# A change to a kernel

A Trainium2 kernel in raw Bass. Each change is traced through the code before it is run; then its result is given, and at the end why.

## The inputs

The reference program's inputs, by name, type and shape:

~~~text
x: float32 [64, 64, 256]
ctx_1024: float32 [64, 256, 256]
mask_BxS2_bf1: bool [64, 256]
L0_xattn_Wq: float32 [256, 256]
L0_xattn_bq: float32 [256]
L0_xattn_Wk: float32 [256, 256]
L0_xattn_bk: float32 [256]
L0_xattn_Wv: float32 [256, 256]
L0_xattn_bv: float32 [256]
L0_xattn_Wo: float32 [256, 256]
L0_xattn_bo: float32 [256]
L0_attn_w_qkv: float32 [256, 768]
L0_attn_proj_matrix: float32 [16, 16, 64]
L0_attn_w_out: float32 [256, 256]
L0_attn_b_out: float32 [256]
L0_ffn_ln1_w: float32 [256]
L0_ffn_c_attn_w: float32 [256, 768]
L0_ffn_c_proj_w: float32 [256, 256]
L0_ffn_ln2_w: float32 [256]
L0_ffn_router_w: float32 [256, 8]
L0_ffn_w1: float32 [256, 4096]
L0_ffn_w2: float32 [4096, 256]
~~~

## The kernel

This version passes the check below. Parts that the changes do not touch are left out, as marked.

~~~python
from contextlib import ExitStack
import concourse.bass as bass
from concourse import mybir
import numpy as np
F32 = mybir.dt.float32
U32 = mybir.dt.uint32
BF16 = mybir.dt.bfloat16
U8 = mybir.dt.uint8
ALU = mybir.AluOpType
ACT = mybir.ActivationFunctionType
AX = mybir.AxisListType
P = 128
B, SQ, D = 64, 64, 256
SK = 256
NH, HD = 16, 16
C = D // P
NP_ = NH // 2
FEAT = 64
E, FF = 8, 512
FB = FF // P
TILES = B * SQ // P
SLOTS = 2
ITERS = TILES // SLOTS
TOP = 2
ROWS = TOP * B * SQ
BLOCKS = ROWS // P + E
XW = D + 4
# ... lines 28 to 49 stand in the diff
             + ["var3", "xn3", "kB", "vB", "s3A", "m3A", "d3A", "s3B", "m3B", "d3B", "sumA", "sumB", "r3", "o3", "x3"]
             + ["var4", "xn4", "lg", "top", "ix", "ixf", "oh", "dl", "gate", "rk", "meta"])
POOL_STEPS = ["rs1", "xb1", "rs2", "xb2", "rs0", "rs3", "rs4", "sum", "copy", "sent"]
EPE_STEPS = ["xT", "up", "hT", "down"]
# ... lines 54 to 62 stand in the diff
             ("kpB", "dve", "kpB"), ("qpA", "dve", "qpA"), ("qpB", "dve", "qpB"), ("kvA", "act", "kv"),
             ("kvB", "dve", "kv"), ("aoA", "dve", "ao"), ("aoB", "dve", "ao"), ("aT2", "act", "aT2"),
             ("w2", "dve", "x2")]
# ... lines 66 to 71 stand in the diff
    def __init__(self, name, sems, steps):
# ... lines 73 to 75 left out
    def tick(self, u, name):
        assert self.steps[self.at[u] % len(self.steps)] == name, (name, self.steps[self.at[u] % len(self.steps)])
        self.at[u] += 1
        return self.sems[u], 1
    def done(self, u, name, i, bank=None):
        count = self.steps.index(name)
        if bank is not None and engine_that_reads(bank) == self.name:
            count = max(count, freed_at(bank, self.steps))
        return self.sems[u], i * len(self.steps) + self.credits[u] + count + 1
    def done_before(self, u, name, i):
        return self.sems[u], i * len(self.steps) + self.credits[u] - len(self.steps) + self.steps.index(name) + 1
# ... lines 87 to 93 left out
def build(nc, x, ctxT, mask, wq, bq, wk, bk, wv, bv, wo, bo, wqkv, proj, wout, bout, ln1, wattn, wproj, ln2,
          router, w1, w2, ident_d, hmask_d, causal_d, iota_d, before_d, earlier_d, row_d, dst_d, sorted_d, base_d, result_d, out):
    with ExitStack() as ctx:
        def sb(name, shape, dt=F32):
            return ctx.enter_context(nc.sbuf_tensor(name, shape, dt))
        def per_slot(name, shape, dt=F32):
            return [sb(f"{name}_{u}", shape, dt) for u in range(SLOTS)]
# ... lines 101 to 107 stand in the diff
        Wqkv, Wattn = (sb(n, [P, C, 3 * D]) for n in ("Wqkv", "Wattn"))
        Wout, Wproj = (sb(n, [P, C, D]) for n in ("Wout", "Wproj"))
        PB = sb("PB", [P, C, 8 * FEAT])
        Wr = sb("Wr", [P, C, E])
        before = sb("before", [P, P], BF16)
        ones_b = sb("ones_b", [P, P], BF16)
        earlier = sb("earlier", [P, E, E])
        W1 = sb("W1", [P, C, E * FF])
        W2 = sb("W2", [P, E * FB, D])
        bqT, bkT, bvT, ln1T, ln2T = (sb(n, [P, C]) for n in ("bqT", "bkT", "bvT", "ln1T", "ln2T"))
        bo_b, bout_b = (sb(n, [P, D]) for n in ("bo_b", "bout_b"))
        mhalf = sb("mhalf", [P, 1])
        x_in = per_slot("x_in", [P, D])
        ctxs = per_slot("ctxs", [P, C, 2, SK])
        mraw = per_slot("mraw", [P, 2, SK], U8)
        madd = per_slot("madd", [P, 2, SK])
# ... lines 124 to 130 left out
        qs = per_slot("qs", [P, C, P])
        qB = per_slot("qB", [P, 4, C, 2, 2, SQ])
        kT = per_slot("kT", [P, C, 2, SK])
# ... lines 134 to 141 stand in the diff
        at = xn
        qk = [pb[u][2][:, :, :].rearrange("p b (c t) -> p (b c) t", t=P) for u in range(SLOTS)]
        VW = NP_ * 34 + 30
        v2 = per_slot("v2", [P, 2, VW])
        kvb = per_slot("kvb", [P, 2, VW])
        kB = per_slot("kB", [P, C, 2, 8, SQ])
# ... lines 148 to 154 stand in the diff
        sc = [pb[u][0][:, 1, :] for u in range(SLOTS)]
        pos = per_slot("pos", [P, TOP], U32)
        dst = per_slot("dst", [P, TOP])
        used = sb("used", [P, E])
        first = sb("first", [P, E])
# ... lines 160 to 164 left out
        pbf = [[pb[u][r][:, :, :].rearrange("p a b -> p (a b)") for r in range(3)] for u in range(SLOTS)]
        ring = [[ctx.enter_context(nc.psum_tensor(f"ring{r}_{u}", [P, 512], F32)) for r in range(RING)]
# ... lines 167 to 175 left out
        ye = [(x_in[u], xres[u])[h] for u, h in VS]
        where = [sb(f"where_{v}", [P, 1], U32) for v in range(ESLOTS)]
        yd = [half_of(kT[u][:, :, :, :].rearrange("p a b c -> p (a b c)"), h, TOP * D) for u, h in VS]
# ... lines 179 to 185 stand in the diff
        block_loaded = [sem(f"block_loaded{v}") for v in range(ESLOTS)]
        result_sent = [sem(f"result_sent{v}") for v in range(ESLOTS)]
        tile_loaded = [sem(f"tile_loaded{v}") for v in range(ESLOTS)]
        first_added = [sem(f"first_added{v}") for v in range(ESLOTS)]
        second_added = [sem(f"second_added{v}") for v in range(ESLOTS)]
# ... lines 191 to 197 left out
        zeroed = sem("zeroed")
        ones_set = sem("ones_set")
        x_loaded = [sem(f"x_loaded{u}") for u in range(SLOTS)]
        ctx_loaded = [sem(f"ctx_loaded{u}") for u in range(SLOTS)]
        mask_loaded = [sem(f"mask_loaded{u}") for u in range(SLOTS)]
# ... lines 203 to 207 left out
        pe_ = Progress("pe", [sem(f"pe_steps{u}") for u in range(SLOTS)], PE_STEPS)
        act_ = Progress("act", [sem(f"act_steps{u}") for u in range(SLOTS)], ACT_STEPS)
        dve_ = Progress("dve", [sem(f"dve_steps{u}") for u in range(SLOTS)], DVE_STEPS)
        pool_ = Progress("pool", [sem(f"pool_steps{u}") for u in range(SLOTS)], POOL_STEPS)
        engine_of = {"act": act_, "dve": dve_}
        def bank(u, name):
            return ring[u][GROUP_AT[name] % RING]
        def reader_of(name):
            return engine_of[engine_that_reads(name)]
        def bank_free(u, name, i):
            engine = reader_of(name)
            return engine.sems[u], i * len(engine.steps) + engine.credits[u] + freed_at(name, engine.steps) + 1
        CHAIN = 10 + 21
        ITERS_WRITTEN = 2
        def in_turn(engine, half):
            half(0, 0, None, None)
            with engine.Fori(0, ITERS - 1) as i:
                half(1, i, 0, i)
                half(0, i + 1, 1, i)
# ... lines 227 to 286 stand in the diff
                for v in range(ESLOTS):
                    sp.wait_ge(*edve_.done_before(v, "y", i))
                    sp.sem_inc(sp_wait_taken, 1)
                    sp.dma_start(xs[v], sorted_d[bass.ds((i * ESLOTS + v) * P, P), :]).then_inc(block_loaded[v], 16)
# ... lines 291 to 303 left out
        def _(pool):
# ... lines 305 to 319 left out
            for u in range(SLOTS):
                for b in range(2):
                    ones = v2[u][SQ * b:SQ * b + SQ, b, 0:NP_ * 34].rearrange("p (h w) -> p h w", w=17)[:, :, 16:17]
                    pool.memset(ones, 1.0).then_inc(zeroed, 1)
            for u in range(SLOTS):
# ... lines 325 to 331 stand in the diff
            def add_bias(u, i, n, src, bias):
                pool.tensor_tensor(xres[u][:, :], src[u][:, :], bias[:, :], ALU.add).then_inc(*pool_.tick(u, f"xb{n}"))
            def add_blocks(u, i):
                pool.tensor_tensor(xb[u][:, 0:D], xb[u][:, 0:D], xa[u][:, :], ALU.add).then_inc(*pool_.tick(u, "sum"))
# ... lines 336 to 349 left out
            def half(f, fi, s, si):
                def first(step, *args):
                    if f is not None:
                        step(f, fi, *args)
                def second(step, *args):
                    if s is not None:
                        step(s, si, *args)
# ... lines 357 to 362 left out
                first(rstd, 2)
# ... lines 364 to 369 stand in the diff
                    pool.wait_ge(*edve_.done(v, "y", i))
                    pool.sem_inc(pool_wait_taken, 1)
                    pool.indirect_dma_start(result_d, bass.IndirectOffsetOnAxis(ap=where[v][:, 0:1], axis=0), ye[v][:, :], None,
# ... lines 373 to 382 left out
        def _(pe):
            for u in range(SLOTS):
# ... lines 385 to 391 stand in the diff
                pe.wait_ge(*engine.done(u, step, i, bank=name))
                if reader_of(name) is not engine:
                    pe.wait_ge(*bank_free(u, name, i))
# ... lines 395 to 397 left out
            def features(u, name, col, w, w0, rhs, n):
                for c in range(C):
                    m = pe.matmul(bank(u, name)[:, col:col + n], w[:, c, w0:w0 + P], rhs(c),
                                  start=c == 0, stop=c == C - 1)
                return m
            def project_out(u, i, name, w, step, engine):
                pe.wait_ge(*engine.done(u, step, i, bank=name))
                if reader_of(name) is not engine:
                    pe.wait_ge(*bank_free(u, name, i))
# ... lines 407 to 428 stand in the diff
                pe.wait_ge(*act_.done(u, "xT1", i, bank="q1"))
                if reader_of("q1") is not act_:
                    pe.wait_ge(*bank_free(u, "q1", i))
# ... lines 432 to 578 left out
            def a_pair(u, i, p):
                if p + 2 < NP_:
                    a_scores(u, i, p + 2)
                a_probs_t(u, i, p)
                if p:
                    a_pv(u, i, p - 1)
            def half(f, fi, s, si):
                def first(step, *args):
                    if f is not None:
                        step(f, fi, *args)
# ... lines 589 to 597 stand in the diff
                first(a_q)
# ... lines 599 to 614 left out
                second(c_pv)
# ... lines 616 to 622 stand in the diff
                second(d_route)
# ... lines 624 to 626 left out
            pe.wait_ge(experts_in, 32)
            with pe.Fori(0, BLOCKS // ESLOTS) as i:
# ... lines 629 to 664 left out
                e3 = e_up(3)
# ... lines 666 to 672 left out
        def _(act):
            for u in range(SLOTS):
                act.sem_inc(act_.sems[u], act_.credits[u])
                act.sem_inc(stored[u], 16)
# ... lines 677 to 683 stand in the diff
                src = bank(u, name)
                if scale is None:
                    a = act.activation(dst[:, :, :].rearrange("p c t -> p (c t)"), src[:, 0:C * P], ACT.Copy)
                else:
# ... lines 688 to 703 stand in the diff
                act.wait_ge(*pe_.done(u, "q1", i))
                for c in range(C):
                    a = act.activation(qs[u][:, c, :], bank(u, "q1")[:, c * P:(c + 1) * P], ACT.Identity,
                                       bias=bqT[:, c:c + 1])
                a.then_inc(*act_.tick(u, "q1"))
                act.wait_ge(*act_.done(u, "q1", i))
# ... lines 710 to 716 stand in the diff
            def b_out_t(u, i):
# ... lines 718 to 722 left out
            def d_x_t(u, i):
                copy_out(u, i, "xT4", xT[u], ln2T)
            def d_store(u, i):
                act.wait_ge(*dve_.done(u, "gate", i))
# ... lines 727 to 737 stand in the diff
                act.activation(pT[u][p % 2][:, :, :].rearrange("p a b -> p (a b)"), bank(u, f"pT{p}")[:, :],
                               ACT.Copy).then_inc(*act_.tick(u, f"pT{p}"))
# ... lines 740 to 750 left out
            def b_kv(u, i):
                act.wait_ge(*pe_.done(u, "kvA", i))
                src = bank(u, "kvA")[:, :].rearrange("p (j b w) -> p b j w", j=4, b=2)
                dst = kvb[u][:, :, 0:4 * 34].rearrange("p b (j w) -> p b j w", w=34)
# ... lines 755 to 758 left out
            def c_q(u, i):
                act.wait_ge(*pe_.done(u, "qk3", i))
                act.activation(qk[u][:, :, :].rearrange("p c t -> p (c t)"), bank(u, "qk3")[:, :],
                               ACT.Copy).then_inc(*act_.tick(u, "qk3"))
                act.wait_ge(*act_.done(u, "qk3", i))
# ... lines 764 to 775 stand in the diff
                    act.activation(pT[u][n][:, :, :].rearrange("p a b -> p (a b)"), bank(u, name)[:, :],
                                   ACT.Copy).then_inc(*act_.tick(u, name))
            def d_gate(u, i):
                act.wait_ge(*dve_.done(u, "dl", i))
                act.activation(gt[u][:, 32:33], gt[u][:, 24:25], ACT.Exp).then_inc(*act_.tick(u, "eg"))
            def half(f, fi, s, si):
                def first(step, *args):
                    if f is not None:
                        step(f, fi, *args)
# ... lines 785 to 798 stand in the diff
                first(a_exp, 2)
# ... lines 800 to 812 left out
                first(a_exp, 7)
# ... lines 814 to 819 stand in the diff
                first(b_qk)
# ... lines 821 to 846 left out
        def _(dve):
            for u in range(SLOTS):
                dve.sem_inc(dve_.sems[u], dve_.credits[u])
                if u:
# ... lines 851 to 857 stand in the diff
            def link(u, i, ins):
                ins.then_inc(chain_links[u], 1)
                chained[u] += 1
                dve.wait_ge(chain_links[u], i * CHAIN + u * 3 * CHAIN + (chained[u] - 1) % CHAIN + 1)
# ... lines 862 to 867 left out
            def normalize(u, i, n, src, dst=xn):
                dve.wait_ge(*pool_.done(u, f"rs{n}", i))
                dve.tensor_scalar(dst[u][:, 0:D], src[:, 0:D], mv[u][:, 0:1], mv[u][:, 3:4], ALU.subtract,
                                  ALU.mult).then_inc(*dve_.tick(u, f"xn{n}"))
            def a_stats(u, i):
                dve.wait_ge(x_loaded[u], (i + 1) * 16)
                stats(u, i, 1, x_in[u])
# ... lines 875 to 888 stand in the diff
                dve.sem_inc(wait_taken, 1)
# ... lines 890 to 900 stand in the diff
                dve.wait_ge(*dve_.done(u, f"ri{p}", i))
# ... lines 902 to 937 left out
            def b_kv(u, i):
                dve.wait_ge(*pe_.done(u, "kvB", i))
                src = bank(u, "kvB")[:, :].rearrange("p (j b w) -> p b j w", j=4, b=2)
                dst = kvb[u][:, :, 4 * 34:8 * 34].rearrange("p b (j w) -> p b j w", w=34)
# ... lines 942 to 988 left out
            def c_keys(u, i):
                dve.wait_ge(*act_.done(u, "qk3", i))
# ... lines 991 to 997 stand in the diff
                src = bank(u, "v3")[:, :].rearrange("p (b j h d) -> p b j h d", b=2, j=NP_, h=2)
                dst = vB[u][:, :, 0:D].rearrange("p b (j h d) -> p b j h d", j=NP_, h=2)
# ... lines 1000 to 1003 left out
            def heads(ap):
                return ap.rearrange("p (h k) -> p h k", k=SQ)
            def c_max(u, i):
                for n, half in enumerate("AB"):
                    dve.wait_ge(*pe_.done(u, f"s3{half}", i))
                    dve.tensor_tensor(heads(pbf[u][n]), heads(bank(u, f"s3{half}")[:, :]),
# ... lines 1010 to 1020 stand in the diff
                    dve.wait_ge(*act_.done(u, f"e3{half}", i))
                    dve.tensor_reduce(su[u][:, 8 * n:8 * n + 8], heads(pbf[u][n]), AX.X,
                                      ALU.add).then_inc(*dve_.tick(u, f"sum{half}"))
                dve.wait_ge(*dve_.done(u, "sumB", i))
                dve.reciprocal(ri[u][:, :], su[u][:, :]).then_inc(*dve_.tick(u, "r3"))
# ... lines 1026 to 1038 left out
            def d_top(u, i):
                g = gt[u]
                dve.wait_ge(*pe_.done(u, "rt", i))
                dve.tensor_copy(g[:, 0:8], bank(u, "rt")[:, 0:E]).then_inc(*dve_.tick(u, "lg"))
                dve.wait_ge(*dve_.done(u, "lg", i))
                dve.sem_inc(wait_taken, 1)
                dve.max(g[:, 8:16], g[:, 0:8]).then_inc(*dve_.tick(u, "top"))
                dve.wait_ge(*dve_.done(u, "top", i))
                dve.sem_inc(wait_taken, 1)
                dve.max_index(gix[u][:, :], g[:, 8:16], g[:, 0:8]).then_inc(*dve_.tick(u, "ix"))
# ... lines 1049 to 1059 stand in the diff
                dve.wait_ge(*act_.done(u, "eg", i))
                link(u, i, dve.tensor_scalar(g[:, 33:34], g[:, 32:33], 1.0, None, ALU.add))
                link(u, i, dve.reciprocal(xb[u][:, D:D + 1], g[:, 33:34]))
                dve.tensor_tensor(xb[u][:, D + 1:D + 2], xb[u][:, D:D + 1], g[:, 32:33],
                                  ALU.mult).then_inc(*dve_.tick(u, "gate"))
            def d_place(u, i):
                s, r = sc[u], rk[u]
                end, over, over2, new, skip, ahead = (s[:, n * E:(n + 1) * E] for n in range(6))
                at_, hop = s[:, 48:64], s[:, 64:80]
# ... lines 1069 to 1071 left out
                dve.tensor_copy(r[:, :], bank(u, "rk")[:, 0:2 * TOP * E]).then_inc(*dve_.tick(u, "rk"))
# ... lines 1073 to 1087 left out
                dve.tensor_tensor(hop[:, 0:E], over, ahead, ALU.mult)
                link(u, i, dve.scalar_tensor_tensor(out=used[:, :], in0=new, scalar=-float(P), in1=end, op0=ALU.mult, op1=ALU.add))
                dve.tensor_reduce(hop[:, E:E + 1], new, AX.X, ALU.add)
# ... lines 1091 to 1097 stand in the diff
                dve.wait_ge(*pool_.done(u, "copy", i))
                for k in range(TOP):
# ... lines 1100 to 1106 left out
            def half(f, fi, s, si):
                def first(step, *args):
                    if f is not None:
                        step(f, fi, *args)
                def second(step, *args):
                    if s is not None:
                        step(s, si, *args)
# ... lines 1114 to 1149 left out
                second(d_top)
# ... lines 1151 to 1156 stand in the diff
                def e_hT(v):
# ... lines 1158 to 1182 left out
_INS = ["x", "ctx_1024", "mask_BxS2_bf1", "L0_xattn_Wq", "L0_xattn_bq", "L0_xattn_Wk", "L0_xattn_bk", "L0_xattn_Wv",
# ... lines 1184 to 1186 left out
def kernel(**inputs):
    import concourse.bacc as bacc
    from concourse.bass_utils import run_bass_kernel_spmd
    arrays = {n: np.ascontiguousarray(inputs[n]) for n in _INS}
    arrays["x"] = arrays["x"].reshape(B * SQ, D)
# ... lines 1192 to 1199 stand in the diff
    empty = np.zeros((P, XW), np.uint32)
# ... lines 1201 to 1212 left out
~~~

## The check

Each version is built for the chip and then run in the instruction-level simulator with its race detector on. The run must end, and the outputs must be finite and agree with the reference within bounds. A version can fail by a data race, a semaphore race, a deadlock, NaN or inf, wrong values, a read of memory that it has not written, or a refusal by the build. The simulator fills memory that was never written with NaN and refuses most reads of bytes that still belong to an earlier tile.

## Change 1, to the kernel above

~~~diff
--- before.py
+++ after.py
@@ -28,22 +28,24 @@
 NOWHERE = 1 << 20
 ESLOTS = 4
 SCALE = float(HD) ** -0.5
+assert SCALE == 0.25
 EPS = 1e-5
-NEG = -3.4e38
+MASKED = 3.4e38
 RING = 3
-PE_STEPS = (["k1a", "k1b", "v1a", "v1b", "xT1", "q1", "s0", "s1"]
+NEXT = ["k1a", "k1b", "v1a", "v1b"]
+PE_STEPS = (["xT1", "q1", "s0", "s1"]
             + [n for p in range(NP_) for n in (([f"s{p + 2}"] if p + 2 < NP_ else []) + [f"pT{p}"] + ([f"pv{p - 1}"] if p else []))]
             + [f"pv{NP_ - 1}", "w1"]
             + ["xT2", "qk2", "v2", "kpA", "kpB", "qpA", "qpB", "kvA", "kvB", "aoA", "aoB", "aT2", "w2"]
             + ["xT3", "qk3", "v3", "s3A", "s3B", "pT3A", "pT3B", "o3A", "o3B", "aT3", "w3"]
-            + ["xT4", "rt", "rk"])
-ACT_STEPS = (["k1a", "k1b", "v1a", "v1b", "xT1", "q1", "qB", "exp0"] + [n for p in range(NP_) for n in (([f"exp{p + 1}"] if p + 1 < NP_ else []) + [f"pT{p}"])]
+            + NEXT + ["xT4", "rt", "rk"])
+ACT_STEPS = (["xT1", "q1", "qB", "exp0"] + [n for p in range(NP_) for n in (([f"exp{p + 1}"] if p + 1 < NP_ else []) + [f"pT{p}"])]
              + ["xT2", "qk2", "ekA", "ekB", "eqA", "eqB", "kv", "aT2"]
              + ["xT3", "qk3", "kB", "e3A", "e3B", "pT3A", "pT3B", "aT3"]
-             + ["xT4", "eg"])
-DVE_STEPS = (["var1", "xn1", "madd", "qB", "max0", "nb0", "max1", "nb1"]
+             + NEXT + ["xT4", "eg"])
+DVE_STEPS = (["var1", "xn1", "madd", "qB", "min0", "min1"]
              + [n for p in range(NP_) for n in ([f"ri{p}", f"nrm{p}"]
-                                                + ([f"max{p + 2}", f"nb{p + 2}"] if p + 2 < NP_ else []))]
+                                                + ([f"min{p + 2}"] if p + 2 < NP_ else []))]
              + ["o1a", "o1", "x1"]
              + ["var2", "xn2", "v2", "tkA", "kpA", "tkB", "kpB", "tqA", "qpA", "tqB", "qpB", "kv",
                 "den", "rden", "ao", "x2", "var0", "h0"]
@@ -54,9 +56,8 @@
 EACT_STEPS = ["xT", "gelu"]
 EDVE_STEPS = ["hT", "y"]
 EPOOL_STEPS = ["sent"]
-GROUPS = ([("k1a", "act", "k1a"), ("k1b", "act", "k1b"), ("v1a", "act", "v1a"), ("v1b", "act", "v1b"),
-           ("xT1", "act", "xT1"), ("q1", "act", "q1"), ("s0", "dve", "max0"), ("s1", "dve", "max1")]
-          + [n for p in range(NP_) for n in (([(f"s{p + 2}", "dve", f"max{p + 2}")] if p + 2 < NP_ else [])
+GROUPS = ([("xT1", "act", "xT1"), ("q1", "act", "q1"), ("s0", "dve", "min0"), ("s1", "dve", "min1")]
+          + [n for p in range(NP_) for n in (([(f"s{p + 2}", "dve", f"min{p + 2}")] if p + 2 < NP_ else [])
                                              + [(f"pT{p}", "act", f"pT{p}")])]
           + [("w1", "dve", "x1")]
           + [("xT2", "act", "xT2"), ("qk2", "act", "qk2"), ("v2", "dve", "v2"), ("kpA", "dve", "kpA"),
@@ -66,6 +67,7 @@
           + [("xT3", "act", "xT3"), ("qk3", "act", "qk3"), ("v3", "dve", "vB"), ("s3A", "dve", "s3A"),
              ("s3B", "dve", "s3B"), ("pT3A", "act", "pT3A"), ("pT3B", "act", "pT3B"), ("o3A", "dve", "o3"),
              ("o3B", "dve", "o3"), ("aT3", "act", "aT3"), ("w3", "dve", "x3")]
+          + [(name, "act", name) for name in NEXT]
           + [("xT4", "act", "xT4"), ("rt", "dve", "lg"), ("rk", "dve", "rk")])
 GROUP_AT = {name: n for n, (name, _, _) in enumerate(GROUPS)}
 class Progress:
@@ -101,7 +103,7 @@
         def sem(name):
             return ctx.enter_context(nc.semaphore(name))
         ident = sb("ident", [P, P])
-        hmask = sb("hmask", [P, 2])
+        hmask = sb("hmask", [P, 4])
         causal = sb("causal", [P, SQ])
         iota8 = sb("iota8", [P, E])
         Wq, Wk, Wv, Wo = (sb(n, [P, C, D]) for n in ("Wq", "Wk", "Wv", "Wo"))
@@ -134,8 +136,7 @@
         vS = per_slot("vS", [P, 2, 2, D])
         pb = [[sb(f"pb{r}_{u}", [P, 2, SK]) for r in range(3)] for u in range(SLOTS)]
         pT = [[sb(f"pT{r}_{u}", [P, 4, P]) for r in range(2)] for u in range(SLOTS)]
-        mx = per_slot("mx", [P, 2 * NP_])
-        nb = per_slot("nb", [P, 2 * NP_])
+        mn = per_slot("mn", [P, 2 * NP_])
         su = per_slot("su", [P, 2 * NP_])
         ri = per_slot("ri", [P, 2 * NP_])
         aT = qs
@@ -148,7 +149,6 @@
         vB = per_slot("vB", [P, 2, D + 32])
         gt = per_slot("gt", [P, 64])
         gix = per_slot("gix", [P, 8], U32)
-        oh = per_slot("oh", [P, TOP * E])
         ohb = per_slot("ohb", [P, TOP * E], BF16)
         rk = per_slot("rk", [P, 2 * TOP * E])
         cum8 = [pb[u][0][:, 0, 0:E * E].rearrange("p (a b) -> p a b", a=E) for u in range(SLOTS)]
@@ -179,7 +179,10 @@
         bd = [half_of(vS[u][:, :, :, :].rearrange("p a b c -> p (a b c)"), h, XW) for u, h in VS]
         banks = [b for u in range(SLOTS) for b in ring[u] + [psO[u]]]
         ebank = [banks[2 * v:2 * v + 2] for v in range(ESLOTS)]
+        first_weights_in = sem("first_weights_in")
         weights_in = sem("weights_in")
+        first_made = [sem(f"first_made{u}") for u in range(SLOTS)]
+        first_kept = [sem(f"first_kept{u}") for u in range(SLOTS)]
         experts_in = sem("experts_in")
         rows_cleared = sem("rows_cleared")
         rows_sent = [sem(f"rows_sent{u}") for u in range(SLOTS)]
@@ -227,60 +230,65 @@
             half(1, ITERS - 1, 0, ITERS - 1)
             half(None, None, 1, ITERS - 1)
         block = ctx.enter_context(nc.Block())
-        loads = [
-            (ident[:, :], ident_d), (hmask[:, :], hmask_d), (causal[:, :], causal_d),
-            (iota8[:, :], iota_d), (before[:, :], before_d), (earlier[:, :, :], earlier_d),
-            *((dst[u][:, :], dst_d[u]) for u in range(SLOTS)),
-            (Wq[:, :, :], wq.rearrange("(c p) n -> p c n", p=P)),
-            (bqT[:, :], bq.rearrange("(c p) -> p c", p=P)),
+        first_loads = [
+            (ident[:, :], ident_d),
             (Wk[:, :, :], wk.rearrange("(c p) n -> p c n", p=P)),
             (bkT[:, :], bk.rearrange("(c p) -> p c", p=P)),
             (Wv[:, :, :], wv.rearrange("(c p) n -> p c n", p=P)),
+            (bo_b[:, :], bo.rearrange("(o n) -> o n", o=1).to_broadcast([P, D])),
+            (Wq[:, :, :], wq.rearrange("(c p) n -> p c n", p=P)),
+            (bqT[:, :], bq.rearrange("(c p) -> p c", p=P)),
+            (hmask[:, :], hmask_d),
             (bvT[:, :], bv.rearrange("(c p) -> p c", p=P)),
-            (bo_b[:, :], bo.rearrange("(o n) -> o n", o=1).to_broadcast([P, D])),
+            (bout_b[:, :], bout.rearrange("(o n) -> o n", o=1).to_broadcast([P, D])),
+        ]
+        loads = [
             (Wo[:, :, :], wo.rearrange("(c p) n -> p c n", p=P)),
             (Wqkv[:, :, :], wqkv.rearrange("(c p) n -> p c n", p=P)),
             (Wout[:, :, :], wout.rearrange("(c p) n -> p c n", p=P)),
-            (bout_b[:, :], bout.rearrange("(o n) -> o n", o=1).to_broadcast([P, D])),
             (ln1T[:, :], ln1.rearrange("(c p) -> p c", p=P)),
             (Wattn[:, :, :], wattn.rearrange("(c p) n -> p c n", p=P)),
             (Wproj[:, :, :], wproj.rearrange("(c p) n -> p c n", p=P)),
+            (causal[:, :], causal_d), (iota8[:, :], iota_d), (before[:, :], before_d), (earlier[:, :, :], earlier_d),
+            *((dst[u][:, :], dst_d[u]) for u in range(SLOTS)),
             (ln2T[:, :], ln2.rearrange("(c p) -> p c", p=P)),
             (Wr[:, :, :], router.rearrange("(c p) n -> p c n", p=P)),
         ]
+        NF = len(first_loads)
         NW = len(loads) + NH
         @block.sync
         def _(sp):
             with nc.allow_non_contiguous_dma(reason="biases laid along partitions, once"):
-                for dst, src in loads:
-                    sp.dma_start(dst, src).then_inc(weights_in, 16)
-            sp.wait_ge(zeroed, 1)
-            for h in range(NH):
-                r = HD * (h % 8)
-                sp.dma_start(PB[r:r + HD, h // 8, FEAT * (h % 8):FEAT * (h % 8) + FEAT], proj[h]).then_inc(weights_in, 16)
-            sp.wait_ge(weights_in, 16 * NW)
-            sp.dma_start(sorted_d.rearrange("(s p) n -> s p n", p=P),
-                         row_d.unsqueeze(0).to_broadcast([BLOCKS, P, XW])).then_inc(rows_cleared, 16)
-            sp.dma_start(W1[:, :, :], w1.rearrange("(c p) n -> p c n", p=P)).then_inc(experts_in, 16)
-            sp.dma_start(W2[:, :, :], w2.rearrange("(f p) n -> p f n", p=P)).then_inc(experts_in, 16)
-            with sp.Fori(0, ITERS) as i:
+                for dst_, src in first_loads:
+                    sp.dma_start(dst_, src).then_inc(first_weights_in, 16)
+            def load_x(u, t):
+                sp.dma_start(x_in[u][:, :], x[bass.ds((t * SLOTS + u) * P, P), :]).then_inc(x_loaded[u], 16)
+            def load_mask(u, t):
+                sp.dma_start(mraw[u][:, :, :], mask[bass.ds((t * SLOTS + u) * 2, 2), :].rearrange("(o b) k -> o b k", o=1)
+                             .to_broadcast([P, 2, SK])).then_inc(mask_loaded[u], 16)
+            def load_context(u, t):
+                for b in range(2):
+                    sp.dma_start(ctxs[u][:, :, b, :], ctxT[bass.ds(((t * SLOTS + u) * 2 + b) * D, D), :]
+                                 .rearrange("(c p) k -> p c k", p=P)).then_inc(ctx_loaded[u], 16)
+            for u in range(SLOTS):
+                load_context(u, 0)
+                load_x(u, 0)
+                load_mask(u, 0)
+            for u in range(SLOTS):
+                sp.wait_ge(first_made[u], len(NEXT))
+            with sp.Fori(0, ITERS - 1) as i:
                 for u in range(SLOTS):
-                    sp.wait_ge(*dve_.done_before(u, "xn1", i))
+                    sp.wait_ge(*dve_.done(u, "xn1", i))
                     sp.sem_inc(sp_wait_taken, 1)
-                    sp.wait_ge(*pool_.done_before(u, "xb1", i))
+                    sp.wait_ge(*pool_.done(u, "xb1", i))
                     sp.sem_inc(sp_wait_taken, 1)
-                    sp.dma_start(x_in[u][:, :], x[bass.ds((i * SLOTS + u) * P, P), :]).then_inc(x_loaded[u], 16)
-                    sp.wait_ge(*dve_.done_before(u, "madd", i))
+                    load_x(u, i + 1)
+                    sp.wait_ge(*dve_.done(u, "madd", i))
                     sp.sem_inc(sp_wait_taken, 1)
-                    sp.dma_start(mraw[u][:, :, :],
-                                 mask[bass.ds((i * SLOTS + u) * 2, 2), :].rearrange("(o b) k -> o b k", o=1)
-                                 .to_broadcast([P, 2, SK])).then_inc(mask_loaded[u], 16)
+                    load_mask(u, i + 1)
                     sp.wait_ge(*pe_.done_before(u, "v1b", i))
                     sp.sem_inc(sp_wait_taken, 1)
-                    for b in range(2):
-                        sp.dma_start(ctxs[u][:, :, b, :],
-                                     ctxT[bass.ds(((i * SLOTS + u) * 2 + b) * D, D), :]
-                                     .rearrange("(c p) k -> p c k", p=P)).then_inc(ctx_loaded[u], 16)
+                    load_context(u, i + 1)
             for u in range(SLOTS):
                 sp.wait_ge(*pool_.done(u, "sent", ITERS - 1))
             with sp.Fori(0, BLOCKS // ESLOTS) as i:
@@ -325,7 +333,7 @@
                 pool.sem_inc(pool_.sems[u], pool_.credits[u])
             for v in range(ESLOTS):
                 pool.sem_inc(epool_.sems[v], epool_.credits[v])
-            pool.wait_ge(weights_in, 16 * NW)
+            pool.wait_ge(first_weights_in, 16 * NF)
             def rstd(u, i, n):
                 pool.wait_ge(*dve_.done(u, f"var{n}", i))
                 pool.tensor_tensor(mv[u][:, 3:4], mv[u][:, 2:3], mhalf[:, :], ALU.pow).then_inc(*pool_.tick(u, f"rs{n}"))
@@ -364,6 +372,8 @@
                 first(add_bias, 2, xa, bout_b)
                 second(copy_rows)
                 second(sort_rows)
+                if s is None:
+                    pool.wait_ge(weights_in, 16 * NW)
             in_turn(pool, half)
             with pool.Fori(0, BLOCKS // ESLOTS) as i:
                 def send(v):
@@ -385,7 +395,7 @@
                 pe.sem_inc(pe_.sems[u], pe_.credits[u])
             for v in range(ESLOTS):
                 pe.sem_inc(epe_.sems[v], epe_.credits[v])
-            pe.wait_ge(weights_in, 16 * NW)
+            pe.wait_ge(first_weights_in, 16 * NF)
             pe.wait_ge(state_set, SLOTS + 4)
             pe.wait_ge(zeroed, 1 + 4 * SLOTS + 2 * SLOTS)
             def transpose_x(u, i, name, source, step, engine=dve_):
@@ -407,22 +417,26 @@
                 for c in range(C):
                     m = pe.matmul(bank(u, name)[:, 0:D], aT[u][:, c, :], w[:, c, :], start=c == 0, stop=c == C - 1)
                 m.then_inc(*pe_.tick(u, name))
-            def a_keys(u, i):
-                pe.wait_ge(ctx_loaded[u], (i + 1) * 32)
-                for c2, name in enumerate(("k1a", "k1b")):
-                    pe.wait_ge(*bank_free(u, name, i))
-                    m = features(u, name, 0, Wk, c2 * P,
-                                 lambda c: ctxs[u][:, c, :, :].rearrange("p b k -> p (b k)"), 2 * SK)
-                    m.then_inc(*pe_.tick(u, name))
-            def a_values(u, i):
-                for b, name in enumerate(("v1a", "v1b")):
-                    pe.wait_ge(*bank_free(u, name, i))
-                    for kh in range(2):
-                        for c in range(C):
-                            m = pe.matmul(bank(u, name)[:, kh * D:(kh + 1) * D],
-                                          ctxs[u][:, c, b, kh * P:(kh + 1) * P], Wv[:, c, :],
-                                          start=c == 0, stop=c == C - 1)
-                    m.then_inc(*pe_.tick(u, name))
+            def project_context(u, n, psum):
+                if n < C:
+                    for c in range(C):
+                        m = pe.matmul(psum[:, :], Wk[:, c, n * P:(n + 1) * P], ctxs[u][:, c, :, :].rearrange("p b k -> p (b k)"),
+                                      start=c == 0, stop=c == C - 1)
+                    return m
+                for kh in range(2):
+                    for c in range(C):
+                        m = pe.matmul(psum[:, kh * D:(kh + 1) * D], ctxs[u][:, c, n - C, kh * P:(kh + 1) * P], Wv[:, c, :],
+                                      start=c == 0, stop=c == C - 1)
+                return m
+            def next_context(u, i, *parts):
+                if isinstance(i, int) and i == ITERS - 1:
+                    for n in parts:
+                        pe.sem_inc(*pe_.tick(u, NEXT[n]))
+                    return
+                pe.wait_ge(ctx_loaded[u], (i + 2) * 32)
+                for n in parts:
+                    pe.wait_ge(*bank_free(u, NEXT[n], i))
+                    project_context(u, n, bank(u, NEXT[n])).then_inc(*pe_.tick(u, NEXT[n]))
             def a_x_t(u, i):
                 transpose_x(u, i, "xT1", xn[u], "xn1")
             def a_q(u, i):
@@ -589,9 +603,7 @@
                 def second(step, *args):
                     if s is not None:
                         step(s, si, *args)
-                first(a_keys)
                 second(b_keys)
-                first(a_values)
                 second(b_queries)
                 first(a_x_t)
                 second(b_kv)
@@ -616,7 +628,11 @@
                 second(c_out_t)
                 first(a_pair, 7)
                 second(c_project)
+                second(next_context, 0, 1)
+                second(next_context, 2, 3)
                 first(a_pv, 7)
+                if s is None:
+                    pe.wait_ge(weights_in, 16 * NW)
                 first(a_project)
                 second(d_x_t)
                 first(b_x_t)
@@ -677,7 +693,14 @@
             for v in range(ESLOTS):
                 act.sem_inc(eact_.sems[v], eact_.credits[v])
                 act.sem_inc(out_stored[v], 16)
-            act.wait_ge(weights_in, 16 * NW)
+            with nc.allow_non_contiguous_dma(reason="layer norms' weights laid along partitions, once"):
+                for dst_, src in loads:
+                    act.dma_start(dst_, src).then_inc(weights_in, 16)
+            act.wait_ge(zeroed, 1)
+            for h in range(NH):
+                r = HD * (h % 8)
+                act.dma_start(PB[r:r + HD, h // 8, FEAT * (h % 8):FEAT * (h % 8) + FEAT], proj[h]).then_inc(weights_in, 16)
+            act.wait_ge(first_weights_in, 16 * NF)
             act.wait_ge(zeroed, 1 + 4 * SLOTS + 2 * SLOTS)
             def copy_out(u, i, name, dst, scale=None):
                 act.wait_ge(*pe_.done(u, name, i))
@@ -688,16 +711,19 @@
                     for c in range(C):
                         a = act.activation(dst[:, c, :], src[:, c * P:(c + 1) * P], ACT.Copy, scale=scale[:, c:c + 1])
                 a.then_inc(*act_.tick(u, name))
-            def a_keys(u, i):
-                for c, name in enumerate(("k1a", "k1b")):
-                    act.wait_ge(*pe_.done(u, name, i))
-                    act.activation(kT[u][:, c, :, :].rearrange("p b k -> p (b k)"), bank(u, name)[:, :], ACT.Identity,
-                                   bias=bkT[:, c:c + 1]).then_inc(*act_.tick(u, name))
-            def a_values(u, i):
-                for b, name in enumerate(("v1a", "v1b")):
-                    act.wait_ge(*pe_.done(u, name, i))
-                    act.activation(vS[u][:, b, :, :].rearrange("p k n -> p (k n)"), bank(u, name)[:, :],
-                                   ACT.Copy).then_inc(*act_.tick(u, name))
+            def keep_context(u, n, psum):
+                if n < C:
+                    return act.activation(kT[u][:, n, :, :].rearrange("p b k -> p (b k)"), psum[:, :], ACT.Identity,
+                                          bias=bkT[:, n:n + 1])
+                return act.activation(vS[u][:, n - C, :, :].rearrange("p k n -> p (k n)"), psum[:, :], ACT.Copy)
+            def next_context(u, i, *parts):
+                if isinstance(i, int) and i == ITERS - 1:
+                    for n in parts:
+                        act.sem_inc(*act_.tick(u, NEXT[n]))
+                    return
+                for n in parts:
+                    act.wait_ge(*pe_.done(u, NEXT[n], i))
+                    keep_context(u, n, bank(u, NEXT[n])).then_inc(*act_.tick(u, NEXT[n]))
             def a_x_t(u, i):
                 copy_out(u, i, "xT1", xT[u])
             def a_q(u, i):
@@ -710,7 +736,7 @@
                 for j in range(4):
                     r = slice(32 * j, 32 * j + 32)
                     a = act.activation(qB[u][r, j, :, :, 1, :].rearrange("p c b q -> p (c b) q"),
-                                       qs[u][r, :, :].rearrange("p c (b q) -> p (c b) q", b=2), ACT.Copy, scale=hmask[r, 1:2])
+                                       qs[u][r, :, :].rearrange("p c (b q) -> p (c b) q", b=2), ACT.Copy, scale=hmask[r, 3:4])
                 a.then_inc(*act_.tick(u, "qB"))
             def b_x_t(u, i):
                 copy_out(u, i, "xT2", xT[u])
@@ -727,11 +753,11 @@
                 act.wait_ge(*pool_.done(u, "sum", i))
                 act.dma_start(base_d[bass.ds((i * SLOTS + u) * P, P), :], xb[u][:, :]).then_inc(stored[u], 16)
             def a_exp(u, i, p):
-                act.wait_ge(*dve_.done(u, f"nb{p}", i))
+                act.wait_ge(*dve_.done(u, f"min{p}", i))
                 for b in range(2):
                     n = 2 * p + b
-                    a = act.activation(pb[u][p % 3][:, b, :], pb[u][p % 3][:, b, :], ACT.Exp, bias=nb[u][:, n:n + 1],
-                                       scale=SCALE, accum_out=su[u][:, n:n + 1])
+                    a = act.activation(pb[u][p % 3][:, b, :], pb[u][p % 3][:, b, :], ACT.Exp, bias=mn[u][:, n:n + 1],
+                                       scale=-1.0, accum_out=su[u][:, n:n + 1])
                 a.then_inc(*act_.tick(u, f"exp{p}"))
             def a_pt(u, i, p):
                 act.wait_ge(*pe_.done(u, f"pT{p}", i))
@@ -764,12 +790,12 @@
                 for j in range(4):
                     r = slice(32 * j, 32 * j + 32)
                     a = act.activation(kB[u][r, :, :, 2 * j + 1, :].rearrange("p c b k -> p (c b) k"),
-                                       qk[u][r, C:2 * C, :].rearrange("p c (b k) -> p (c b) k", b=2), ACT.Copy, scale=hmask[r, 1:2])
+                                       qk[u][r, C:2 * C, :].rearrange("p c (b k) -> p (c b) k", b=2), ACT.Copy, scale=hmask[r, 3:4])
                 a.then_inc(*act_.tick(u, "kB"))
             def c_exp(u, i):
                 for n, half in enumerate("AB"):
                     act.wait_ge(*dve_.done(u, f"d3{half}", i))
-                    act.activation(pbf[u][n], pbf[u][n], ACT.Exp, scale=SCALE).then_inc(*act_.tick(u, f"e3{half}"))
+                    act.activation(pbf[u][n], pbf[u][n], ACT.Exp, scale=-1.0).then_inc(*act_.tick(u, f"e3{half}"))
             def c_pt(u, i):
                 for n, name in enumerate(("pT3A", "pT3B")):
                     act.wait_ge(*pe_.done(u, name, i))
@@ -785,14 +811,18 @@
                 def second(step, *args):
                     if s is not None:
                         step(s, si, *args)
-                first(a_keys)
                 second(b_exp, "k")
-                first(a_values)
                 second(b_exp, "q")
                 first(a_x_t)
                 second(b_kv)
                 first(a_q)
                 first(a_exp, 0)
+                if s is None:
+                    act.wait_ge(weights_in, 16 * NW)
+                    act.dma_start(sorted_d.rearrange("(s p) n -> s p n", p=P),
+                                  row_d.unsqueeze(0).to_broadcast([BLOCKS, P, XW])).then_inc(rows_cleared, 16)
+                    act.dma_start(W1[:, :, :], w1.rearrange("(c p) n -> p c n", p=P)).then_inc(experts_in, 16)
+                    act.dma_start(W2[:, :, :], w2.rearrange("(f p) n -> p f n", p=P)).then_inc(experts_in, 16)
                 second(b_out_t)
                 first(a_exp, 1)
                 first(a_pt, 0)
@@ -814,6 +844,8 @@
                 first(a_pt, 6)
                 second(c_out_t)
                 first(a_pt, 7)
+                second(next_context, 0, 1)
+                second(next_context, 2, 3)
                 second(d_x_t)
                 first(b_x_t)
                 second(d_gate)
@@ -851,7 +883,7 @@
                     dve.sem_inc(chain_links[u], u * 3 * CHAIN)
             for v in range(ESLOTS):
                 dve.sem_inc(edve_.sems[v], edve_.credits[v])
-            dve.wait_ge(weights_in, 16 * NW)
+            dve.wait_ge(first_weights_in, 16 * NF)
             dve.wait_ge(state_set, SLOTS + 4)
             dve.wait_ge(zeroed, 1 + 4 * SLOTS + 2 * SLOTS)
             chained = [0] * SLOTS
@@ -875,14 +907,14 @@
             def a_norm(u, i):
                 normalize(u, i, 1, x_in[u])
                 dve.wait_ge(mask_loaded[u], (i + 1) * 16)
-                dve.tensor_scalar(madd[u][:, :, :], mraw[u][:, :, :], -NEG, NEG, ALU.mult,
+                dve.tensor_scalar(madd[u][:, :, :], mraw[u][:, :, :], -MASKED, MASKED, ALU.mult,
                                   ALU.add).then_inc(*dve_.tick(u, "madd"))
             def a_query(u, i):
                 dve.wait_ge(*act_.done(u, "q1", i))
                 for j in range(4):
                     r = slice(32 * j, 32 * j + 32)
                     t = dve.tensor_scalar(qB[u][r, j, :, :, 0, :].rearrange("p c b q -> p (c b) q"),
-                                          qs[u][r, :, :].rearrange("p c (b q) -> p (c b) q", b=2), hmask[r, 0:1], None, ALU.mult)
+                                          qs[u][r, :, :].rearrange("p c (b q) -> p (c b) q", b=2), hmask[r, 2:3], None, ALU.mult)
                 t.then_inc(*dve_.tick(u, "qB"))
             def a_max(u, i, p):
                 dve.wait_ge(*pe_.done(u, f"s{p}", i))
@@ -890,11 +922,8 @@
                 for b in range(2):
                     n = 2 * p + b
                     t = dve.tensor_tensor_reduce(pb[u][p % 3][:, b, :], bank(u, f"s{p}")[:, b * SK:(b + 1) * SK],
-                                                 madd[u][:, b, :], 1.0, NEG, ALU.add, ALU.max, mx[u][:, n:n + 1])
-                t.then_inc(*dve_.tick(u, f"max{p}"))
-                dve.wait_ge(*dve_.done(u, f"max{p}", i))
-                dve.tensor_scalar(nb[u][:, 2 * p:2 * p + 2], mx[u][:, 2 * p:2 * p + 2], -SCALE, None,
-                                  ALU.mult).then_inc(*dve_.tick(u, f"nb{p}"))
+                                                 madd[u][:, b, :], 1.0, MASKED, ALU.add, ALU.min, mn[u][:, n:n + 1])
+                t.then_inc(*dve_.tick(u, f"min{p}"))
             def a_divide(u, i, p):
                 dve.wait_ge(*act_.done(u, f"exp{p}", i))
                 dve.reciprocal(ri[u][:, 2 * p:2 * p + 2], su[u][:, 2 * p:2 * p + 2]).then_inc(*dve_.tick(u, f"ri{p}"))
@@ -991,7 +1020,7 @@
                 for j in range(4):
                     r = slice(32 * j, 32 * j + 32)
                     t = dve.tensor_scalar(kB[u][r, :, :, 2 * j, :].rearrange("p c b k -> p (c b) k"),
-                                          qk[u][r, C:2 * C, :].rearrange("p c (b k) -> p (c b) k", b=2), hmask[r, 0:1], None, ALU.mult)
+                                          qk[u][r, C:2 * C, :].rearrange("p c (b k) -> p (c b) k", b=2), hmask[r, 2:3], None, ALU.mult)
                 t.then_inc(*dve_.tick(u, "kB"))
             def c_value(u, i):
                 dve.wait_ge(*pe_.done(u, "v3", i))
@@ -1010,11 +1039,11 @@
                                       causal[:, :].unsqueeze(1).to_broadcast([P, 8, SQ]),
                                       ALU.add).then_inc(*dve_.tick(u, f"s3{half}"))
                     dve.wait_ge(*dve_.done(u, f"s3{half}", i))
-                    dve.tensor_reduce(mx[u][:, 8 * n:8 * n + 8], heads(pbf[u][n]), AX.X,
-                                      ALU.max).then_inc(*dve_.tick(u, f"m3{half}"))
+                    dve.tensor_reduce(mn[u][:, 8 * n:8 * n + 8], heads(pbf[u][n]), AX.X,
+                                      ALU.min).then_inc(*dve_.tick(u, f"m3{half}"))
                     dve.wait_ge(*dve_.done(u, f"m3{half}", i))
                     dve.tensor_tensor(heads(pbf[u][n]), heads(pbf[u][n]),
-                                      mx[u][:, 8 * n:8 * n + 8].unsqueeze(2).to_broadcast([P, 8, SQ]),
+                                      mn[u][:, 8 * n:8 * n + 8].unsqueeze(2).to_broadcast([P, 8, SQ]),
                                       ALU.subtract).then_inc(*dve_.tick(u, f"d3{half}"))
             def c_sum(u, i):
                 for n, half in enumerate("AB"):
@@ -1049,11 +1078,8 @@
                 dve.wait_ge(*dve_.done(u, "ix", i))
                 dve.tensor_copy(g[:, 16:24], gix[u][:, :]).then_inc(*dve_.tick(u, "ixf"))
                 dve.wait_ge(*dve_.done(u, "ixf", i))
-                for k in range(TOP):
-                    dve.tensor_scalar(oh[u][:, k * E:(k + 1) * E], iota8[:, :], g[:, 16 + k:17 + k], None, ALU.is_equal)
-                for k in range(TOP):
-                    t = dve.tensor_scalar(ohb[u][:, k * E:(k + 1) * E], iota8[:, :], g[:, 16 + k:17 + k], None, ALU.is_equal)
-                t.then_inc(*dve_.tick(u, "oh"))
+                dve.tensor_tensor(ohb[u][:, :].rearrange("p (k e) -> p k e", k=TOP), iota8[:, :].unsqueeze(1).to_broadcast([P, TOP, E]),
+                                  g[:, 16:18].unsqueeze(2).to_broadcast([P, TOP, E]), ALU.is_equal).then_inc(*dve_.tick(u, "oh"))
                 dve.tensor_tensor(g[:, 24:25], g[:, 9:10], g[:, 8:9], ALU.subtract).then_inc(*dve_.tick(u, "dl"))
             def d_gate(u, i):
                 g = gt[u]
@@ -1091,7 +1117,7 @@
                 link(u, i, dve.scalar_tensor_tensor(out=first[:, :], in0=new, scalar=float(P), in1=first[:, :], op0=ALU.mult, op1=ALU.add))
                 link(u, i, dve.tensor_tensor(first[:, :], first[:, :], hop[:, 0:E], ALU.add))
                 link(u, i, dve.scalar_tensor_tensor(out=unused[:, :], in0=hop[:, E:E + 1], scalar=float(P), in1=unused[:, :], op0=ALU.mult, op1=ALU.add))
-                link(u, i, dve.tensor_tensor(at_, at_, oh[u][:, :], ALU.mult))
+                link(u, i, dve.tensor_tensor(at_, at_, ohb[u][:, :], ALU.mult))
                 link(u, i, dve.tensor_reduce(gt[u][:, 40:42], both_(at_), AX.X, ALU.add))
                 dve.wait_ge(*pool_.done_before(u, "sent", i))
                 dve.tensor_copy(pos[u][:, :], gt[u][:, 40:42])
@@ -1151,6 +1177,8 @@
                 second(d_gate)
                 first(b_value)
                 second(d_place)
+                if s is None:
+                    dve.wait_ge(weights_in, 16 * NW)
             in_turn(dve, half)
             assert chained == [CHAIN * ITERS_WRITTEN] * SLOTS, chained
             with dve.Fori(0, BLOCKS // ESLOTS) as i:
@@ -1192,8 +1220,9 @@
     arrays["ctx_1024"] = np.ascontiguousarray(arrays["ctx_1024"].transpose(0, 2, 1)).reshape(B * D, SK)
     q = np.arange(P) % SQ
     arrays["ident"] = np.eye(P, dtype=np.float32)
-    arrays["hmask"] = (np.arange(P)[:, None] // HD % 2 == np.arange(2)[None, :]).astype(np.float32)
-    arrays["causal"] = np.where(np.arange(SQ)[None, :] > q[:, None], NEG, 0.0).astype(np.float32)
+    parity = (np.arange(P)[:, None] // HD % 2 == np.arange(2)[None, :]).astype(np.float32)
+    arrays["hmask"] = np.concatenate([parity, np.where(parity > 0, -SCALE, 0.0).astype(np.float32)], axis=1)
+    arrays["causal"] = np.where(np.arange(SQ)[None, :] > q[:, None], MASKED, 0.0).astype(np.float32)
     arrays["iota8"] = np.tile(np.arange(E, dtype=np.float32), (P, 1))
     arrays["before"] = np.triu(np.ones((P, P), np.float32), 1).astype(mybir.dt.np(BF16))
     arrays["earlier"] = np.broadcast_to(np.tril(np.ones((E, E), np.float32), -1), (P, E, E)).copy()
~~~

### Trace

1. The diff, in order.
 - Constants: `NEG` becomes `MASKED`. `k1a k1b v1a v1b` move to `NEXT`, late in PE, ACT and GROUPS. `max`/`nb` become `min`.
 - Buffers: `hmask` grows to [P,4], `mn` replaces `mx`/`nb`, `oh` goes.
 - Semaphores: `first_weights_in`, `first_made[u]` and `first_kept[u]` are added.
 - SP: `first_loads` (10), then tile 0's context, x and mask, a wait on `first_made`, and a loop of ITERS-1 trips.
 - Pool, PE, DVE: the start wait becomes `first_weights_in`; `weights_in` is awaited later.
 - PE: `a_keys`/`a_values` become `project_context` and `next_context`, called only under `second`.
 - ACT: issues `loads`, PB and the expert loads; `keep_context` and `next_context` replace `a_keys`/`a_values`.
 - DVE: min instead of max, scale folded into `hmask` columns 2 and 3, one one-hot operation into `ohb`.
 - Host: `hmask` and `causal` values.

2. Negated scores. `hmask` columns 2:4 hold -0.25 or 0, so the operands give -SCALE times the score. A masked key gets `mraw * -MASKED + MASKED` = 3.4e38, an open one 0. The reduction is `ALU.min` from MASKED, so `mn` = -max(scaled score). Then `ACT.Exp` with scale -1 and bias `mn` gives exp(score - max). In part c, `d3 = s - mn` and Exp with scale -1 give the same. Both parities use the new columns (DVE 2:3, ACT 3:4), so heads agree. 3.4e38 is below the fp32 maximum. Does `mn` need a wait where `nb` had one? `a_exp` waits for `min{p}`, which the last reduction of the pair increments; the Trainium skill says VectorE is strict FIFO. This closes.

3. One-hot. `ohb` [P,16] viewed as [P,2,8] is compared from `iota8` broadcast and `g[:,16:18]` broadcast, after `dve.wait_ge(*dve_.done(u, "ixf", i))`. The former `oh` reader now takes `ohb`; 0 and 1 are exact in bf16. `iota8` now arrives through `weights_in`, and d_top runs only as `second`. In `half(0, 0, None, None)` DVE awaits `16 * NW` at its end, before the first `second`. This closes.

4. Weights split. The first list has 10 entries: ident, Wk, bkT, Wv, bo_b, Wq, bqT, hmask, bvT, bout_b. NF = 10, so 160 is reachable. `loads` has 7 entries before `dst` (Wo, Wqkv, Wout, ln1T, Wattn, Wproj, causal), then iota8, before, earlier, two dst, ln2T, Wr: 14. NW = 14 + 16 = 30, and ACT issues 14 + 16 DMAs, total 480. PE waits for it before `first(a_project)`, the first printed use of Wo. ACT waits after `a_exp` 0 in the s-None half, and its DMA issues precede that wait. The waits are for whole totals, so partial counts do no harm.

5. Step lists. In `half(0, 0, None, None)` the first tile runs xT1 through w1 and more; `second(next_context, 0, 1)` and `(2, 3)` tick k1a to v1b after w3 and before xT4, matching the list position. In the last half, `i == ITERS - 1` = 15 is an int, and PE and ACT each increment four times without work. When i is the loop register, the test is false and a real projection runs. The counts agree.

6. Context of the last loop trip. SP trip i loads tile i+1 after `pe_.done_before(u, "v1b", i)`. At i=0 that is satisfied by credits, so it does not protect tile 0's context; this is what `first_made` is meant to protect. SP loads tile 0 into `ctxs` before the loop, making `ctx_loaded` 32. PE's `next_context` with i=0 waits `(0 + 2) * 32` = 64, so it projects tile 1.

7. Question: who projects tile 0? In the printed file after the change, `project_context` is called from one place, `project_context(u, n, bank(u, NEXT[n]))` in `next_context`. `keep_context` likewise is called only from ACT's `next_context`. Both are reached only through `second(...)`. In the prologue `half(0, 0, None, None)` s is None, so `second` does nothing. In the next half, `half(1, 0, 0, 0)`, `second` runs for slot 0 at i=0 and gives tile 1 of that slot. No call covers tile 0.

8. Could an unprinted line do it? Left-out lines are untouched by the change, and the names `project_context`, `keep_context`, `first_made` and `first_kept` are new, so they cannot stand there. The hunk offsets agree: PE's part ends at +16 after `-616,6 +628,10`, and the next hunk is `-677 +693`, also +16. ACT's hunks continue 23, 26, 30, 32 with no lines unaccounted for. No line is hidden.

9. First consequence. `first_made[u]` is created and awaited by `sp.wait_ge(first_made[u], len(NEXT))`, that is 4, for both slots. Nothing increments it; `first_kept` is neither incremented nor awaited. SP stays there with value 0. Its loop never loads tile 1's x, mask or context. PE's `next_context` then waits for 64 with 32 held, and DVE's `a_stats` at i=1 waits `x_loaded` 32 with 16 held. A hang is certain if execution gets that far.

10. Second consequence, earlier in time. Tile 0 of slot 0 needs no SP work beyond what is already issued: x, mask and the 10 first weights all precede the SP wait. So xn1, xT1, q1 and qB proceed. PE then goes to `s0`, whose key operand is `kT[0]`. The body of `a_scores` is in left-out lines, but the keys' only printed producer is the Identity activation into `kT[u][:, n, :, :]`, now never executed for tile 0. The other printed name on those bytes is `yd`, for the combine stage after the experts.

11. Would a wait in `a_scores` hold PE back instead? Its lines are left out. A wait there on `act_.done(u, "k1a", i)` would now sit behind later steps and hang at once; the printed lines do not decide it. The old ACT order made qB imply the keys, so a wait on qB alone sufficed, and the new lists place k1a after the scores. On that reading PE reads `kT[0]` while nothing has written it, and the NaN fill meets the first score matmul. `vS[0]` is read unwritten by `pv0` as well.

12. Remaining places. The expert loads on ACT follow its `weights_in` wait and still count 32. `sorted_d` clearing precedes them on ACT; `row_d` is an input. `bass.ds((t * SLOTS + u) * P, P)` with t = i+1 reaches at most 15, in bounds. No further fault appears.

13. Weighing. The missing projection of tile 0 has two effects: the score matmul reads `kT[0]` never written, and SP waits for ever on `first_made`. The read comes first in time, within the first tile, while the hang shows only when all engines have stopped. The forecast is a read of unwritten memory; a hang is the alternative if the simulator lets the NaN operand through.

Verdict before the run: it reads memory that it has not written, or goes out of bounds (chance of passing: 2 in 100).

### Result

The version read memory that it had not written, or went out of bounds.

~~~text
RuntimeError: Attempt to read data for sbuf tensor kT_0 (id: 59) accessed memory that's uninitialized
~~~

## Trying a fix

Steps 7 to 11 found this. The message's `kT_0` is slot 0's key tile, `kT[0]`; its id 59 is only an allocation number. Tile 0 needs its four projections and copies before the pipeline, counted by `first_made` and `first_kept`, in both slots; this also supplies `vS`.

~~~diff
--- before.py
+++ after.py
@@ -438,4 +438,12 @@
                     pe.wait_ge(*bank_free(u, NEXT[n], i))
                     project_context(u, n, bank(u, NEXT[n])).then_inc(*pe_.tick(u, NEXT[n]))
+            for u in range(SLOTS):
+                pe.wait_ge(ctx_loaded[u], 32)
+                for n in range(len(NEXT)):
+                    if n >= RING:
+                        pe.wait_ge(first_kept[u], n - RING + 1)
+                    project_context(u, n, ring[u][n % RING]).then_inc(first_made[u], 1)
+            for u in range(SLOTS):
+                pe.wait_ge(first_kept[u], len(NEXT))
             def a_x_t(u, i):
                 transpose_x(u, i, "xT1", xn[u], "xn1")
@@ -725,4 +733,8 @@
                     act.wait_ge(*pe_.done(u, NEXT[n], i))
                     keep_context(u, n, bank(u, NEXT[n])).then_inc(*act_.tick(u, NEXT[n]))
+            for u in range(SLOTS):
+                for n in range(len(NEXT)):
+                    act.wait_ge(first_made[u], n + 1)
+                    keep_context(u, n, ring[u][n % RING]).then_inc(first_kept[u], 1)
             def a_x_t(u, i):
                 copy_out(u, i, "xT1", xT[u])
~~~

PE projects each slot's tile 0, reusing ring bank 0 for the fourth part only after the first copy. It enters the pipeline once both `first_kept` counts are 4, so keys, values and banks are ready. SP gets its `first_made` count of 4. No step count changes and no memory is added. The remaining risk is a hidden race around the bare `sem_inc` ticks of the last tile, or in a left-out line. Chance of passing: 86 in 100.

The patched version failed with a semaphore race.

~~~text
SemaphoreRace: DVE (I-4360) waits for semaphore $168 pe_steps0 >= 979, which can be met by PE (I-1725) (incremented it to 978), PE (I-1739) (incremented it to 979) and also by PE (I-1725) (incremented it to 978), PE (I-1740) (incremented it to 980): on hardware the wait may pass after either.
~~~

### A second try, on top of the first

The first fault is gone and a hidden one shows. `PE_STEPS` has 58 steps and `w3` is at index 50. For i = 15 its count is 870 + 51 + credits; 58 credits make the message's 979, and 978 is `aT3`. So I-1739 is `w3`'s last matmul, and I-1740, to 980, is the `sem_inc` for `k1a` in `next_context`. That increment runs on the sequencer and can precede the matmul's completion, letting DVE read early. The change's last-tile branch omitted the ordering. PE must wait for its own `w3` before these increments; then each is ordered after what DVE counted. Waiting in DVE for more would not order PE's increments. ACT has the same slip: its `sem_inc` calls follow the `aT3` activation of that slot with no wait for it between, so it must wait for `aT3`.

~~~diff
--- before.py
+++ after.py
@@ -431,4 +431,5 @@
             def next_context(u, i, *parts):
                 if isinstance(i, int) and i == ITERS - 1:
+                    pe.wait_ge(*pe_.done(u, "w3", i))
                     for n in parts:
                         pe.sem_inc(*pe_.tick(u, NEXT[n]))
@@ -727,4 +728,5 @@
             def next_context(u, i, *parts):
                 if isinstance(i, int) and i == ITERS - 1:
+                    act.wait_ge(*act_.done(u, "aT3", i))
                     for n in parts:
                         act.sem_inc(*act_.tick(u, NEXT[n]))
~~~

Each wait is for an increment issued earlier by the same engine in the same slot, so it cannot deadlock. The bare increments now follow the completed `w3` and `aT3`, and one another, so no wait can count them in place of those steps. Counts and memory stay as they were. Left-out waits on other steps, and later numerical faults not reached so far, are the remaining risk. Chance of passing: 87 in 100.

The patched version passed the check.

The run confirms that both patches together pass; the patched version was not run on a chip. The fault is cured. The `aT3` wait on ACT was tested by no run alone, and the message named PE only. PE waits for `first_kept` of both slots before any half, so PE's pipeline work on slot 0 cannot overlap slot 1's copies. The "58 credits" were inferred from 979, since the credits stand in left-out lines.

## Why change 1 failed

The deciding rule, no read before a write, comes from the message; the missing writer comes from the code. Before the change, `first(a_keys)` and `first(a_values)` ran for the tile itself and protected these lines. The message does not name the reader; it is likely the first score matmul.

The second fault lay behind the first. Where every increment adds 1, as these steps do, a wait for a count is safe from an increment that it did not count only if that increment is ordered after the wait or after the counted ones. The Trainium skill's page "PSUM — Partial Sum Buffer" says that an increment on the sequencer does not show that earlier engine work has completed. The former steps had no bare ticks after `w3`.

A chip would be harmed too (not run): tile 0 would use whatever bytes lay in `kT[0]`, and SP would wait for ever. With only the first repair, DVE could read the bank before `w3` was complete.

The trace in hindsight. The forecast was right. Step 7 decided it: `second` is empty in the prologue, so nothing projects tile 0.

Step 4 is false in "7 entries before `dst`": ten stand there, since iota8, before and earlier also precede it; the total of 14 holds.

Step 12 is false in "No further fault appears". On the last tile the `sem_inc` calls had no wait before them, and the first try's run reported the race on PE. The patched version waits for `w3` there, and for `aT3` on ACT.

Steps 10 and 11 rested on the left-out `a_scores`; the message shows only that no wait stopped a read of `kT[0]`, and does not say where that read stands.

To carry over. When a projection is moved one tile ahead in a software pipeline, check who produces tile 0's data before the first half reads it, and that every new semaphore that is awaited is also incremented. Where a step becomes a bare increment, order it after the increments that a wait on that semaphore counts, for instance by a wait on the engine's preceding step, or after that wait itself.
